# Modulated gated attention layer followed by a two-choice mixture of experts

A Trainium2 kernel in raw Bass, and a series of changes to it. Each change is traced through the code, then its result is given.

The kernel runs 4096 tokens as eight units of 512 through normalisation, gated attention and routing, with each compute engine walking the steps of `order()` in its own instruction stream. Routed rows are scattered to `to_experts` in DRAM, and 72 blocks of 128 rows then pass through four slots: the tensor engine does the two layers, the scalar engine the Gelu, the vector engine the copies, weights and scaling. The Pool queue scatters each finished block to `from_experts`, from which the last loop gathers both choices per token, adds them, gates them and adds the residual. All order between engines and DMAs comes from explicit semaphores, several of which the Pool queue raises at the start so that the first uses of a slot pass.

## The inputs

The reference program's inputs, by name, type and shape:

~~~text
L0_attn_x: float32 [2, 2048, 128]
L0_attn_ln1_w: float32 [128]
L0_attn_ln1_b: float32 [128]
L0_attn_Wqk: float32 [32, 128]
L0_attn_bqk: float32 [32]
L0_attn_Wv: float32 [256, 128]
L0_attn_bv: float32 [256]
L0_attn_Wg: float32 [256, 128]
L0_attn_bg: float32 [256]
L0_attn_Wo: float32 [128, 256]
L0_attn_bo: float32 [128]
L0_attn_ln2_w: float32 [128]
L0_attn_ln2_b: float32 [128]
L0_attn_gamma: float32 [4, 32]
L0_attn_beta: float32 [4, 32]
L0_attn_pos_emb: float32 [65]
L0_ffn_router_w: float32 [8, 128]
L0_ffn_w1: float32 [8, 128, 512]
L0_ffn_w2: float32 [8, 512, 128]
L0_c: float32 [2, 128]
L0_wmod: float32 [128, 768]
~~~

## The kernel

This version passes the check below. Parts that the changes do not touch are left out, as marked.

~~~python
from contextlib import ExitStack
import concourse.bass as bass
from concourse import mybir
F32 = mybir.dt.float32
BF16 = mybir.dt.bfloat16
I32 = mybir.dt.int32
U32 = mybir.dt.uint32
ALU = mybir.AluOpType
ACT = mybir.ActivationFunctionType
AX = mybir.AxisListType
P = 128
B, N, D = 2, 2048, 128
QK, H = 32, 256
G = 64
NH = 4
E, F, K = 8, 512, 2
T = 4
UT = T * P
UB = N // UT
U = B * UB
NT = B * N // P
CAP = int(1.25 * B * N / E * K)
EB = H // P
FB = F // P
VQ = H + QK
EPS = 1e-5
PITCH = 2 * CAP + P
SPARE = E * PITCH
SLOTS = 4
NB = -(-(K * B * N // P + E) // SLOTS) * SLOTS
ROW = D + 4
NOWHERE = 1 << 20
C_ID, C_TRI, C_COS = 0, P, 2 * P
C_SIN = C_COS + N // P * QK
C_EXP = C_SIN + N // P * QK
C_TOK = C_EXP + E
C_BLK = C_TOK + NT
C_BASE = C_BLK + NB
C_LEN = C_BASE + E
R_VQ, R_GAM, R_BET, R_BO, R_W2, R_B2 = 0, VQ, VQ + P, VQ + 2 * P, VQ + 3 * P, VQ + 4 * P
R_LEN = VQ + 5 * P
# ... lines 42 to 103 left out
def build(nc, x, consts, rows, cols, bias, c_t, w_mod, w_vq, w_g, w_o, w_r, w_1, w_2, out):
    with ExitStack() as ctx:
        def sb(name, shape, dt=F32):
            return ctx.enter_context(nc.sbuf_tensor(name, shape, dt))
        def sem(name):
            return ctx.enter_context(nc.semaphore(name))
        to_experts = nc.dram_tensor("to_experts", (SPARE + P, ROW), F32, kind="Internal").ap()
        from_experts = nc.dram_tensor("from_experts", (K * B * N, D), F32, kind="Internal").ap()
        X = sb("X", [P, NT, D])
# ... lines 113 to 189 left out
        blk_r = sb("blk_r", [P, NB])
        blk_ri = sb("blk_ri", [P, NB], I32)
        own_e = sb("own_e", [P, SLOTS])
        is_first = sb("is_first", [P, SLOTS])
        weight = sb("weight", [P, SLOTS])
        dest = sb("dest", [P, SLOTS], U32)
        w1_b = heads[:].rearrange("p a t h d -> p a (t h d)")
        hid = qk0[:].rearrange("p a t d -> p a (t d)")
        xb = xn[:].rearrange("p a t d -> p (a t d)")[:, 0:SLOTS * ROW].rearrange("p (s r) -> p s r", s=SLOTS)
        xT = zT[:, 0, 0:2 * P].rearrange("p (s t) -> p s t", s=2)
        yb = y[:].rearrange("p a t d -> p (a t) d")
        cmp = headsT[:].rearrange("p a t -> p (a t)")[:, 0:NB * E].rearrange("p (b e) -> p b e", e=E)
        sel = qk0T[:].rearrange("p a t -> p (a t)")[:, 0:NB * E].rearrange("p (b e) -> p b e", e=E)
        ys_lo = vq[:].rearrange("p g t v -> p (g t v)")[:, 0:U // 2 * T * K * D].rearrange(
            "p (u t k d) -> p u t k d", u=U // 2, t=T, k=K)
        ys_hi = gate[:].rearrange("p g e t -> p (g e t)").rearrange("p (u t k d) -> p u t k d", u=U // 2, t=T, k=K)
        ys = [ys_lo[:, u] if u < U // 2 else ys_hi[:, u - U // 2] for u in range(U)]
        bank = [ctx.enter_context(nc.psum_tensor(f"bank{i}", [P, 512], F32)) for i in range(8)]
        p_turn, p_v, p_gate, p_h, p_lkv, p_route = bank[0], bank[1:3], bank[3], bank[4:6], bank[6], bank[7]
# ... lines 209 to 211 left out
        p_total = p_route[:, 2 * P:2 * P + K * E].rearrange("p (k e) -> p k e", k=K)
        p_x, p_hid, p_y = bank[0:2], bank[2:4], bank[4:6]
        const_in = sem("const_in"); mod_in = sem("mod_in"); proj_in = sem("proj_in"); late_in = sem("late_in"); row_in = sem("row_in")
        x_in = [sem(f"x_in{u}") for u in range(U)]
        w1_in = sem("w1_in"); w2_in = sem("w2_in")
# ... lines 217 to 239 left out
        blocks_ready = sem("blocks_ready")
        block_in = [sem(f"block_in{k}") for k in range(SLOTS)]
        x_turned = sem("x_turned"); xT_ready = sem("xT_ready"); w1_ready = sem("w1_ready")
        hid_done = sem("hid_done"); hid_ready = sem("hid_ready"); y_done = sem("y_done")
        meta_step = sem("meta_step"); meta_ready = sem("meta_ready"); y_scaled = sem("y_scaled")
        y_out = [sem(f"y_out{k}") for k in range(SLOTS)]
        y_in = [sem(f"y_in{u}") for u in range(U)]
        taken = sem("taken"); fin_step = sem("fin_step"); fin_ready = sem("fin_ready"); stored = sem("stored")
        block = ctx.enter_context(nc.Block())
        def after(eng, s, value):
            if value > 0:
                eng.wait_ge(s, value)
        def tiles(u):
            return X[:, T * u:T * u + T, :]
        def features(u):
            return hx[:, T * u:T * u + T, 0:D]
        def blocks(eng, step):
            with eng.Fori(0, NB // SLOTS) as i:
                for k in range(SLOTS):
                    step(i * SLOTS + k, k, i)
        @block.sync
        def _(sp):
            sp.dma_start(X[:, 0:T, :], x[0]).then_inc(x_in[0], 16)
            sp.dma_start(cT[:], c_t).then_inc(mod_in, 16)
            sp.dma_start(wmod_s[:], w_mod).then_inc(mod_in, 16)
            sp.dma_start(X[:, T:2 * T, :], x[1]).then_inc(x_in[1], 16)
            sp.dma_start(row[:], rows.partition_broadcast(P)).then_inc(row_in, 16)
            sp.dma_start(con[:], consts).then_inc(const_in, 16)
            sp.dma_start(col[:], cols).then_inc(proj_in, 16)
            sp.dma_start(wvq_s[:], w_vq).then_inc(proj_in, 16)
            sp.dma_start(wg_s[:], w_g).then_inc(proj_in, 16)
            for u in range(2, U):
                sp.dma_start(tiles(u), x[u]).then_inc(x_in[u], 16)
                if u == 2:
                    sp.dma_start(wo_s[:], w_o).then_inc(late_in, 16)
                    sp.dma_start(wr_s[:], w_r).then_inc(late_in, 16)
                    sp.dma_start(bias_s[:], bias).then_inc(late_in, 16)
            sp.dma_start(w1_s[:], w_1).then_inc(w1_in, 16)
            sp.dma_start(w2_s[:], w_2).then_inc(w2_in, 16)
            sp.wait_ge(padded, 2)
            sp.dma_start(from_experts.rearrange("(p n) d -> p n d", p=P),
                         pad[:, 0:D].unsqueeze(1).to_broadcast([P, K * B * N // P, D])).then_inc(cleared, 16)
            sp.dma_start(to_experts[SPARE:SPARE + P, :], pad[:]).then_inc(pads_out, 16)
            sp.wait_ge(pads_known, 1)
            for e in range(E):
                at = sp.value_load(pad_row[0:1, e:e + 1], min_val=0, max_val=SPARE - P)
                sp.dma_start(to_experts[bass.ds(at, P), :], pad[:]).then_inc(pads_out, 16)
            sp.wait_ge(pads_out, 16 * (E + 1))
            sp.wait_ge(scattered, 16 * K * NT)
            sp.wait_ge(blocks_ready, 1)
            def load(j, k, i):
                sp.wait_ge(meta_ready, j + 1)
                sp.wait_ge(x_turned, j + 1)
                at = sp.value_load(blk_ri[0:1, bass.ds(j, 1)], min_val=0, max_val=SPARE)
                sp.dma_start(xb[:, k, :], to_experts[bass.ds(at, P), :]).then_inc(block_in[k], 16)
            blocks(sp, load)
            for k in range(SLOTS):
                sp.wait_ge(y_out[k], 16 * (NB // SLOTS))
            for u in range(U):
                src = from_experts[K * UT * u:K * UT * (u + 1), :].rearrange("(t p k) d -> p t (k d)", p=P, k=K)
                sp.dma_start(ys[u].rearrange("p t k d -> p t (k d)"), src).then_inc(y_in[u], 16)
            for u in range(U):
                sp.wait_ge(fin_ready, u + 1)
                sp.dma_start(out[u], tiles(u)).then_inc(stored, 16)
            sp.wait_ge(stored, 16 * U)
        @block.gpsimd
        def _(pool):
            for s, n in ((meta_ready, SLOTS), (x_turned, SLOTS), (xT_ready, 2), (hid_ready, 2), (hid_done, 2),
                         (y_scaled, 2), (y_done, 2)):
                pool.sem_inc(s, n)
            pool.memset(half[:], -0.5).then_inc(halved, 1)
            pool.memset(pad[:], 0.0).then_inc(padded, 1)
            pool.memset(qk0[:], 0.0).then_inc(zeroed, 1)
            pool.memset(lkv[:], 0.0).then_inc(zeroed, 1)
            pool.memset(att[:], 0.0).then_inc(zeroed, 1)
            pool.memset(ones16[:], 1.0).then_inc(zeroed, 1)
            pool.memset(before[:, 0], 0.0).then_inc(zeroed, 1)
            pool.wait_ge(halved, 1)
            pool.wait_ge(padded, 1)
            pool.memset(pad[:, D:D + 1], float(NOWHERE)).then_inc(padded, 1)
            def inverse_root(i, u):
                pool.wait_ge(var_ready[i], u + 1)
                pool.tensor_tensor(rstd[:, i, u % 2, :], var[:, i, u % 2, :], half[:], ALU.pow)\
                    .then_inc(rstd_ready[i], 1)
                if i < 2:
                    pool.wait_ge(rstd_ready[i], u + 1)
                    pool.tensor_tensor(nmr[:, i, u % 2, :], minus[:, i, u % 2, :], rstd[:, i, u % 2, :], ALU.mult)\
                        .then_inc(nmr_ready[i], 1)
            def modulate(buf, b, scale, shift, ready, step, done, u):
                pool.wait_ge(ready, u + 1)
                pool.wait_ge(mod_done, 1)
                pool.tensor_tensor(buf, buf, mod[:, b, scale:scale + 1, :].to_broadcast([P, T, D]), ALU.mult)\
                    .then_inc(step, 1)
                pool.wait_ge(step, u + 1)
                pool.tensor_tensor(buf, buf, mod[:, b, shift:shift + 1, :].to_broadcast([P, T, D]), ALU.add)\
                    .then_inc(done, 1)
            def scatter(u):
                pool.wait_ge(rows_ready, u + 1)
                for t in range(T):
                    for k in range(K):
                        pool.indirect_dma_start(
                            out=to_experts, out_offset=bass.IndirectOffsetOnAxis(ap=target[:, u, t, k:k + 1], axis=0),
                            in_=hx[:, T * u + t, :], in_offset=None, bounds_check=SPARE - 1, oob_is_err=False)\
                            .then_inc(scattered, 16)
            for step, u in order():
# ... lines 345 to 360 left out
                    pool.tensor_tensor(yn[:, u % 2], yn[:, u % 2], ln2w[:, b:b + 1, :].to_broadcast([P, T, D]),
                                       ALU.mult).then_inc(x2_step, 1)
                    pool.wait_ge(x2_step, min(UB * (b + 1), u + 3) + u + 1)
                    pool.tensor_tensor(tiles(u), tiles(u), yn[:, u % 2], ALU.add).then_inc(x2_ready, 1)
                elif step == "stats_x2":
                    inverse_root(3, u)
                elif step == "norm_x2":
                    modulate(features(u), b, 4, 3, h2n_ready, h2_half, h2_ready, u)
                elif step == "places":
                    scatter(u)
            def scatter_block(j, k, i):
                pool.wait_ge(y_scaled, j + 1 + 2)
                pool.sem_inc(taken, 1)
                pool.indirect_dma_start(
                    out=from_experts, out_offset=bass.IndirectOffsetOnAxis(ap=dest[:, k:k + 1], axis=0),
                    in_=yb[:, k, :], in_offset=None, bounds_check=K * B * N - 1, oob_is_err=False)\
                    .then_inc(y_out[k], 16)
            pool.wait_ge(cleared, 16)
            blocks(pool, scatter_block)
        @block.scalar
        def _(act):
            act.wait_ge(mod_in, 32)
            act.activation(sc[:], cT[:], ACT.Silu).then_inc(c_silu, 1)
            def normalise(i, dst, src, u, done):
                act.wait_ge(nmr_ready[i], u + 1)
                for t in range(T):
                    last = act.activation(dst[:, t, :], src[:, t, :], ACT.Identity, bias=nmr[:, i, u % 2, t:t + 1],
                                          scale=rstd[:, i, u % 2, t:t + 1])
                last.then_inc(done, 1)
            def project(u):
                act.wait_ge(z_turned, u + 1)
                after(act, gate_done, EB * (u - 1))
                act.activation(zT[:, u % 2, :], p_turn[:, :], ACT.Identity, bias=col[:, 1:2], scale=col[:, 0:1])\
                    .then_inc(zt_ready, 1)
                for e in range(EB):
                    act.wait_ge(gate_done, EB * u + e + 1)
                    after(act, go_ready, u - UB + 1)
                    act.activation(gate[:, u % UB, e, :], p_gate[:, :], ACT.Silu, bias=col[:, 2 + e:3 + e])\
                        .then_inc(gate_ready, 1)
            def turn_heads(u):
                act.wait_ge(heads_turned, u + 1)
                after(act, po_done, u - UB + 1)
                act.activation(headsT[:, u % UB, :], p_h[0][:, :], ACT.Copy)
                act.activation(qk0T[:, u % UB, :], p_h[1][:, :], ACT.Copy).then_inc(t_ready, 1)
            act.wait_ge(proj_in, 48)
            for step, u in order():
                if step == "norm_x":
                    after(act, z_ready, u - 1)
                    normalise(0, xn[:, u % 2], tiles(u), u, xn_ready)
                elif step == "norm_u":
                    after(act, z_turned, u - UB + 1)
                    normalise(1, z[:, u % UB], xn[:, u % 2], u, z_ready)
                elif step == "project":
                    project(u)
                elif step == "values":
                    act.wait_ge(vq_biased, T * (u + 1))
                    act.activation(vq[:, u % UB], vq[:, u % UB], ACT.Silu).then_inc(vq_ready, 1)
                elif step == "turn_heads":
                    turn_heads(u)
                elif step == "logits":
                    act.wait_ge(h2_turned, u + 1)
                    after(act, logits_done, u)
                    act.activation(h2T[:, :], p_turn[:, :], ACT.Copy).then_inc(h2t_ready, 1)
                elif step == "places":
                    act.wait_ge(gap_ready, u + 1)
                    act.activation(lean[:, u % 2, :], gap[:, u % 2, :], ACT.Tanh, scale=0.5).then_inc(lean_ready, 1)
            def gelu(j, k, i):
                act.wait_ge(hid_done, j + 1 + 2)
                act.wait_ge(y_done, j + 1)
                act.activation(hid[:, k % 2, :], p_hid[k % 2][:, :], ACT.Gelu).then_inc(hid_ready, 1)
            blocks(act, gelu)
        @block.vector
        def _(dve):
            dve.wait_ge(c_silu, 1)
            dve.tensor_copy(c_rep[:], sc[:, :].unsqueeze(2).to_broadcast([P, B, P])).then_inc(c_spread, 1)
            def mod_vectors():
# ... lines 437 to 444 left out
                dve.wait_ge(mod_step, 5)
                dve.tensor_scalar(mod[:, :, 1::3, :], mod[:, :, 1::3, :], 1.0, None, ALU.add).then_inc(mod_done, 1)
                dve.tensor_scalar(mtmp[:, :, :, 0, :], mod[:, :, 2::3, :], 0.0, 2.0, ALU.is_ge, ALU.mult)
                for b in range(B):
# ... lines 449 to 451 left out
                dve.wait_ge(mod_step, 6)
                dve.tensor_scalar(mtmp[:, :, :, 1, :], mtmp[:, :, :, 1, :], 0.25, None, ALU.max).then_inc(mod_step, 1)
                dve.wait_ge(mod_step, 7)
                for b in range(B):
# ... lines 456 to 464 left out
            def then_stat(ins):
                count["stat"] += 1
                ins.then_inc(stat_step, 1)
                dve.wait_ge(stat_step, count["stat"])
            def then_route(ins):
                count["route"] += 1
                ins.then_inc(route_step, 1)
                dve.wait_ge(route_step, count["route"])
            def variance(i, src, u):
                after(dve, (xn_ready, z_ready, yn_ready, h2n_ready)[i], u - 1)
                for t in range(T):
                    last = dve.bn_stats(stats[:, i, u % 2, t, :], src[:, t, :])
                then_stat(last)
                for t in range(T):
                    last = dve.bn_aggr(mv[:, i, u % 2, t, :], stats[:, i, u % 2, t, :])
                then_stat(last)
                if i < 2:
                    dve.tensor_scalar(minus[:, i, u % 2, :], mv[:, i, u % 2, :, 0], -1.0, None, ALU.mult)
                dve.tensor_scalar(var[:, i, u % 2, :], mv[:, i, u % 2, :, 1], EPS, None, ALU.add)\
                    .then_inc(var_ready[i], 1)
            def normalise(i, dst, src, u, done):
                dve.wait_ge(rstd_ready[i], u + 1)
                for t in range(T):
                    last = dve.tensor_scalar(dst[:, t, :], src[:, t, :], mv[:, i, u % 2, t, 0:1],
                                             rstd[:, i, u % 2, t:t + 1], ALU.subtract, ALU.mult)
                last.then_inc(done, 1)
            def bias_vq(u):
                after(dve, po_done, u - UB + 1)
                for t in range(T):
                    dve.wait_ge(vq_done, T * u + t + 1)
                    dve.tensor_tensor(vq[:, u % UB, t, :], p_v[t % 2][:, 0:VQ], row[:, R_VQ:R_VQ + VQ], ALU.add)\
                        .then_inc(vq_biased, 1)
            def make_heads(u):
# ... lines 498 to 505 left out
                R = QK // 2
# ... lines 507 to 520 left out
            def square_relu(u):
# ... lines 522 to 524 left out
                for a in range(2):
                    last = dve.scalar_tensor_tensor(
                        out=att1[G * a:G * a + G], scalar=1.0 / G,
                        in0=p_sc[G * a:G * a + G, :].rearrange("p (t i) -> p t i", t=T)[:, :, G * a:G * a + G],
                        in1=bias_s[G * a:G * a + G, :].unsqueeze(1).to_broadcast([G, T, G]),
                        op0=ALU.mult, op1=ALU.add)
                last.then_inc(scores_biased, 1)
# ... lines 532 to 537 left out
            def gated(u):
                dve.wait_ge(po_done, u + 1)
                dve.wait_ge(gate_ready, EB * (u + 1))
                after(dve, wo_done, u - 1)
                for e in range(EB):
                    last = dve.tensor_tensor(go[:, u % 2, e, :], p_po[e][:, :], gate[:, u % UB, e, :], ALU.mult)
                last.then_inc(go_ready, 1)
            def bias_out(u):
                dve.wait_ge(wo_done, u + 1)
                after(dve, yn_ready, u - 1)
                dve.tensor_tensor(y[:, u % 2], p_wo[:, :].rearrange("p (t d) -> p t d", t=T),
                                  row[:, R_BO:R_BO + D].unsqueeze(1).to_broadcast([P, T, D]), ALU.add)\
                    .then_inc(y_ready, 1)
                dve.wait_ge(y_ready, u + 1)
                variance(2, y[:, u % 2], u)
            def choose(u):
# ... lines 554 to 559 left out
                for t in range(T):
                    last = dve.max_index(top_i[:, s, t, :], top[:, s, t, :], p_logit[:, t, :])
                dve.tensor_tensor(gap[:, s, :], top[:, s, :, 1], top[:, s, :, 0], ALU.subtract).then_inc(gap_ready, 1)
                dve.wait_ge(gap_ready, u + 1)
                then_route(dve.tensor_copy(first_e[:, s], top_i[:, s, :, 0:K]))
# ... lines 565 to 575 left out
            def rows_of(u):
# ... lines 577 to 580 left out
                dve.tensor_scalar(far[:], place[:], float(CAP), float(NOWHERE), ALU.is_gt, ALU.mult)
                dve.tensor_scalar(side[:, :, 0], place[:, :, 0], -1.0, None, ALU.add)
                dve.tensor_scalar(side[:, :, 1], place[:, :, 1], -1.0, None, ALU.mult)
                then_route(dve.tensor_scalar(base[:], first_e[:, s], float(PITCH), float(CAP), ALU.mult, ALU.add))
                then_route(dve.tensor_tensor(base[:], base[:], side[:], ALU.add))
# ... lines 586 to 589 left out
                dve.tensor_scalar(mark[:, :, 1], lean[:, s, :], 0.5, 0.5, ALU.mult, ALU.add)
                dve.tensor_scalar(mark[:, :, 2], lean[:, s, :], -1.0, None, ALU.mult)
                dve.tensor_copy(mark[:, :, 3], first_e[:, s, :, 0]).then_inc(rows_ready, 1)
            dve.wait_ge(x_in[0], 16)
            for step, u in order():
# ... lines 595 to 609 left out
                elif step == "linear":
                    dve.wait_ge(lkv_done, UB * (u + 1))
                    dve.tensor_scalar(lkv[QK:2 * QK, u, :], p_lkv[QK:2 * QK, 0:H], 1.0 / N, None, ALU.mult)\
                        .then_inc(lkv_ready, 1)
                elif step == "scores":
# ... lines 615 to 631 left out
            dve.wait_ge(totalled, 1)
            then_route(dve.tensor_scalar(cnt[:], p_total, float(CAP), None, ALU.min))
            dve.memset(one_e[:], 1.0)
            dve.tensor_tensor(pad_row[:], expert_row, cnt[:, 0], ALU.add).then_inc(pads_known, 1)
            then_route(dve.tensor_tensor(cnt_all[:], cnt[:, 0], cnt[:, 1], ALU.add))
            then_route(dve.tensor_scalar(cnt_i[:], cnt_all[:], float(P - 1), None, ALU.add))
            then_route(dve.tensor_scalar(cnt_i[:], cnt_i[:], P.bit_length() - 1, None, ALU.logical_shift_right))
            then_route(dve.tensor_copy(cnt_all[:], cnt_i[:]))
            then_route(dve.tensor_tensor_scan(ends[:], one_e[:], cnt_all[:], 0.0, ALU.mult, ALU.add))
            then_route(dve.tensor_tensor(start_row[:], cnt_all[:], ends[:], ALU.subtract))
            then_route(dve.scalar_tensor_tensor(out=start_row[:], in0=start_row[:], scalar=float(P),
                                                in1=expert_row, op0=ALU.mult, op1=ALU.add))
            then_route(dve.tensor_tensor(start_row[:], start_row[:], cnt[:, 1], ALU.subtract))
            then_route(dve.tensor_scalar(blk_r[:], block_row, float(SPARE), 1.0 / P, ALU.add, ALU.mult))
            then_route(dve.tensor_tensor(cmp, ends[:].unsqueeze(1).to_broadcast([P, NB, E]),
                                         blk_r[:].unsqueeze(2).to_broadcast([P, NB, E]), ALU.is_le))
            then_route(dve.tensor_reduce(blk_e[:], cmp, AX.X, ALU.add))
            then_route(dve.tensor_tensor(sel, expert_no.unsqueeze(1).to_broadcast([P, NB, E]),
                                         blk_e[:].unsqueeze(2).to_broadcast([P, NB, E]), ALU.is_equal))
            then_route(dve.tensor_tensor(sel, sel, start_row[:].unsqueeze(1).to_broadcast([P, NB, E]), ALU.mult))
            dve.tensor_scalar(blk_ei[:], blk_e[:], float(E - 1), None, ALU.min)
            then_route(dve.tensor_reduce(blk_r[:], sel, AX.X, ALU.add))
            then_route(dve.scalar_tensor_tensor(out=cmp[:, :, 0], in0=blk_e[:], scalar=float(E), in1=block_row,
                                                op0=ALU.is_lt, op1=ALU.mult))
            then_route(dve.tensor_tensor(blk_r[:], blk_r[:], cmp[:, :, 0], ALU.add))
            dve.tensor_scalar(blk_ri[:], blk_r[:], float(SPARE), None, ALU.add).then_inc(blocks_ready, 1)
            dve.wait_ge(blocks_ready, 1)
            dve.wait_ge(w1_in, 16)
            regs = [dve.alloc_register(f"expert_of{k}") for k in range(SLOTS)]
            def expert_front(j, k):
                e = dve.snap(regs[k], min_val=0, max_val=E - 1)
                dve.wait_ge(hid_done, j + 1)
                dve.tensor_copy(w1_b[:, k % 2, :], w1_s[:, bass.ds(e, 1), :].rearrange("p e f -> p (e f)"))\
                    .then_inc(w1_ready, 1)
                dve.wait_ge(x_turned, j + 1 + SLOTS)
                dve.tensor_copy(xT[:, k % 2, :], p_x[k % 2][:, 0:P]).then_inc(xT_ready, 1)
            def meta(j, k, i, first=False):
                dve.wait_ge(block_in[k], 16 * i + 16)
                if not first:
                    dve.wait_ge(y_out[k], 16 * i)
                dve.tensor_tensor(is_first[:, k:k + 1], xb[:, k, D + 3:D + 4], blk_e[:, bass.ds(j, 1)],
                                  ALU.is_equal).then_inc(meta_step, 1)
                dve.wait_ge(meta_step, j + 1)
                dve.scalar_tensor_tensor(out=weight[:, k:k + 1], in0=is_first[:, k:k + 1],
                                         scalar=xb[:, k, D + 2:D + 3], in1=xb[:, k, D + 1:D + 2],
                                         op0=ALU.mult, op1=ALU.add)
                dve.tensor_tensor(dest[:, k:k + 1], xb[:, k, D:D + 1], is_first[:, k:k + 1], ALU.subtract)\
                    .then_inc(meta_ready, 1)
                dve.wait_ge(meta_ready, j + 1 + SLOTS)
            def scale_out(j, k):
                dve.wait_ge(y_done, j + 1 + 2)
                dve.tensor_scalar(yb[:, k, :], p_y[k % 2][:, 0:D], weight[:, k:k + 1], None, ALU.mult)\
                    .then_inc(y_scaled, 1)
            dve.load(regs, blk_ei[0:1, 0:SLOTS])
            for k in range(2):
                expert_front(k, k)
            def group(i, first=False):
                dve.load(regs, blk_ei[0:1, 2:2 + SLOTS] if first else blk_ei[0:1, bass.ds(i * SLOTS + 2, SLOTS)])
                for k in range(SLOTS):
                    j = i * SLOTS + k
                    expert_front(j + 2, k)
                    meta(j, k, i, first)
                    scale_out(j, k)
            group(0, first=True)
            with dve.Fori(1, NB // SLOTS - 1) as i:
                group(i)
            dve.load(regs, blk_ei[0:1, NB - SLOTS:NB])
            for k in range(SLOTS):
                j = NB - SLOTS + k
                if k + 2 < SLOTS:
                    expert_front(j + 2, k + 2)
                meta(j, k, NB // SLOTS - 1)
                scale_out(j, k)
            for u in range(U):
                dve.wait_ge(y_in[u], 16)
                dve.tensor_tensor(ys[u][:, :, 0, :], ys[u][:, :, 0, :], ys[u][:, :, 1, :], ALU.add).then_inc(fin_step, 1)
                dve.wait_ge(fin_step, 2 * u + 1)
                dve.tensor_tensor(ys[u][:, :, 0, :], ys[u][:, :, 0, :],
                                  mod[:, u // UB, 5:6, :].to_broadcast([P, T, D]), ALU.mult).then_inc(fin_step, 1)
                dve.wait_ge(fin_step, 2 * u + 2)
                dve.tensor_tensor(tiles(u), tiles(u), ys[u][:, :, 0, :], ALU.add).then_inc(fin_ready, 1)
        @block.tensor
        def _(pe):
            pe.wait_ge(c_spread, 1)
            pe.wait_ge(mod_in, 32)
            for b in range(B):
                for j in range(2):
                    pe.matmul(bank[1 + 3 * b + j][:, 0:3 * D], c_rep[:, b, :], wmod_s[:, 3 * D * j:3 * D * (j + 1)],
                              start=True, stop=True).then_inc(mod_step, 1)
            pe.wait_ge(const_in, 16)
            pe.wait_ge(proj_in, 48)
            pe.wait_ge(mod_step, 5)
            n = dict.fromkeys(("project", "turn_heads", "scores", "attend", "project_out", "logits"), 0)
            def project(u):
                pe.wait_ge(z_ready, u + 1)
                after(pe, zt_ready, u)
                after(pe, h2t_ready, n["logits"])
                for t in range(T):
                    last = pe.transpose(p_turn[:, P * t:P * t + P], z[:, u % UB, t, :], ident)
                last.then_inc(z_turned, 1)
                pe.wait_ge(zt_ready, u + 1)
                after(pe, y_ready, n["project_out"])
                for e in range(EB):
                    after(pe, gate_ready, EB * u + e)
                    pe.matmul(p_gate[:, :], wg_s[:, P * e:P * e + P], zT[:, u % 2, :], start=True, stop=True)\
                        .then_inc(gate_done, 1)
                    for t in range(2 * e, 2 * e + 2):
                        after(pe, vq_biased, T * u + t - 1)
                        pe.matmul(p_v[t % 2][:, 0:VQ], zT[:, u % 2, P * t:P * t + P], wvq_s[:], start=True, stop=True)\
                            .then_inc(vq_done, 1)
            def turn_heads(u):
                pe.wait_ge(heads_ready, u + 1)
                after(pe, t_ready, u)
                after(pe, go_ready, n["attend"])
                after(pe, scores_biased, n["scores"])
                for t in range(T):
                    pe.transpose(p_h[0][:, P * t:P * t + P], heads[:, u % 2, t].rearrange("p h d -> p (h d)"), ident)
                    last = pe.transpose(p_h[1][:, P * t:P * t + P], qk0[:, u % 2, t, :], ident)
                last.then_inc(heads_turned, 1)
                for t in range(T):
                    last = pe.matmul(p_lkv[QK:2 * QK, 0:H], heads[:, u % 2, t, 3, :], vq[:, u % UB, t, 0:H],
                                     start=(u % UB == 0 and t == 0), stop=(u % UB == UB - 1 and t == T - 1))
                last.then_inc(lkv_done, 1)
            def scores(u):
                pe.wait_ge(t_ready, u + 1)
                pe.wait_ge(late_in, 48)
                pe.wait_ge(lkv_ready, u // UB + 1)
                after(pe, scores_biased, u)
                for t in range(T):
                    last = pe.matmul(p_sc[:, P * t:P * t + P], qk0T[:, u % UB, P * t:P * t + P],
                                     headsT[:, u % UB, P * t:P * t + P], start=True, stop=True)
                last.then_inc(scores_done, 1)
            def attend(u):
                b = u // UB
                pe.wait_ge(t_ready, n["turn_heads"])
                after(pe, go_ready, u)
                pe.wait_ge(att_ready, u + 1)
                for e in range(EB):
                    for t in range(T):
                        tile = p_po[e][:, P * t:P * t + P]
                        pe.matmul(tile, lkv[:, b, P * e:P * e + P], headsT[:, u % UB, P * t:P * t + P],
                                  start=True, stop=False)
                        last = pe.matmul(tile, vq[:, u % UB, t, P * e:P * e + P], att[:, u % 2, t, :],
                                         start=False, stop=True)
                last.then_inc(po_done, 1)
            def project_out(u):
                pe.wait_ge(go_ready, u + 1)
                after(pe, gate_ready, EB * n["project"])
                after(pe, y_ready, u)
                for t in range(T):
                    for e in range(EB):
                        last = pe.matmul(p_wo[:, P * t:P * t + P], go[:, u % 2, e, P * t:P * t + P], wo_s[:, e, :],
                                         start=(e == 0), stop=(e == EB - 1))
                last.then_inc(wo_done, 1)
            def logits(u):
                pe.wait_ge(h2_ready, u + 1)
                after(pe, zt_ready, n["project"])
                after(pe, h2t_ready, u)
                for t in range(T):
                    last = pe.transpose(p_turn[:, P * t:P * t + P], hx[:, T * u + t, 0:D], ident)
                last.then_inc(h2_turned, 1)
                pe.wait_ge(h2t_ready, u + 1)
                after(pe, rows_ready, u)
                for t in range(T):
                    last = pe.matmul(p_logit[:, t, :], h2T[:, P * t:P * t + P], wr_s[:], start=True, stop=True)
                last.then_inc(logits_done, 1)
            def places(u):
                pe.wait_ge(oh_ready, u + 1)
                pe.wait_ge(tri_ready, 1)
                flat = p_route[:, P:P + T * K * E]
                pe.matmul(flat, ones16[:], before[:, T * u:T * u + T].rearrange("p t k e -> p (t k e)"),
                          start=True, stop=False)
                pe.matmul(flat, tri16[:], oh[:, u % 2].rearrange("p t k e -> p (t k e)"),
                          start=False, stop=True).then_inc(counted, 1)
            for step, u in order():
                if step == "project":
# ... lines 808 to 823 left out
            pe.matmul(p_route[:, 2 * P:2 * P + K * E], ones16[:], before[:, NT].rearrange("p k e -> p (k e)"),
                      start=True, stop=True).then_inc(totalled, 1)
            pe.wait_ge(w2_in, 16)
            pe.wait_ge(blocks_ready, 1)
            regs = [pe.alloc_register(f"expert_of{k}") for k in range(SLOTS)]
            def turn_x(j, k, loads):
                pe.wait_ge(block_in[k], 16 * loads)
                pe.wait_ge(xT_ready, j + 1)
                pe.transpose(p_x[k % 2][:, 0:P], xb[:, k, 0:D], ident).then_inc(x_turned, 1)
            def first_layer(j, k):
                pe.wait_ge(xT_ready, j + 1 + 2)
                pe.wait_ge(w1_ready, j + 1)
                pe.wait_ge(hid_ready, j + 1)
                for f in range(FB):
                    last = pe.matmul(p_hid[k % 2][:, P * f:P * f + P], w1_b[:, k % 2, P * f:P * f + P], xT[:, k % 2, :],
                                     start=True, stop=True)
                last.then_inc(hid_done, 1)
            def second_layer(j, k, e):
                pe.wait_ge(hid_ready, j + 1 + 2)
                pe.wait_ge(y_scaled, j + 1)
                for f in range(FB):
                    last = pe.matmul(p_y[k % 2][:, 0:D], hid[:, k % 2, P * f:P * f + P],
                                     w2_s[:, bass.ds(e, 1), f, :].rearrange("p e d -> p (e d)"),
                                     start=(f == 0), stop=(f == FB - 1))
                last.then_inc(y_done, 1)
            turn_x(0, 0, 1)
            first_layer(0, 0)
# ... lines 851 to 868 left out
def kernel(**inputs):
# ... lines 870 to 874 left out
    def at(name):
        return a["L0_attn_" + name]
# ... lines 877 to 882 left out
    consts = np.concatenate([np.eye(P), np.triu(np.ones((P, P))), cos, sin, np.tile(np.arange(E), (P, 1)),
                             2 * token + 1, np.tile(np.arange(NB) * P - SPARE, (P, 1)),
                             np.tile(np.arange(E) * PITCH + CAP, (P, 1))], 1).astype(np.float32)
# ... lines 886 to 907 left out
    args = [nc.dram_tensor(k, v.shape, mb.dt.from_np(v.dtype), kind="ExternalInput").ap() for k, v in arrays.items()]
    out = nc.dram_tensor("out", (U, P, T, D), mb.dt.float32, kind="ExternalOutput").ap()
# ... lines 910 to 913 left out
~~~

## The check

Each version is built for the chip and then run in the instruction-level simulator with its race detector on. The run must end, and the outputs must be finite and agree with the reference within bounds. A version can fail by a data race (a PSUM bank conflict among them), a semaphore race, a deadlock, NaN or inf, wrong values, a read of memory that it has not written, or a refusal by the build. The simulator fills memory that was never written with NaN and refuses most reads of bytes that still belong to an earlier tile.

## Change 1, to the kernel above

~~~diff
--- before.py
+++ after.py
@@ -754,7 +754,6 @@
                 last.then_inc(lkv_done, 1)
             def scores(u):
                 pe.wait_ge(t_ready, u + 1)
-                pe.wait_ge(late_in, 48)
                 pe.wait_ge(lkv_ready, u // UB + 1)
                 after(pe, scores_biased, u)
                 for t in range(T):
~~~

The change removes the tensor engine's wait on `late_in` from `scores`, leaving the loads of `wo_s`, `wr_s` and `bias_s` as they were. Two things are to be checked: whether `wo_s` and `wr_s` are known to have landed before `project_out` and `logits` read them, and whether `bias_s` is known to have landed before the vector engine's `scalar_tensor_tensor` in `square_relu` reads it.

SP issues the loads of `wo_s`, `wr_s` and `bias_s` in the trip `u == 2`, and the load of `tiles(3)` in the next. That tile has 128 partitions. By the Trainium skill's page "DMA: Bandwidth & Descriptors" such a DMA runs on all 16 engines, and each engine's increment lands only after every earlier write of that engine. So `x_in[3]` at 16 also means that the three earlier loads have landed.

`project_out(0)` needs `go_ready`, hence `po_done` from `attend(0)`, which reads `lkv`. The vector engine fills `lkv` after `dve.wait_ge(lkv_done, UB * (u + 1))`, a count of 4, and the fourth comes from unit 3's `vq`, computed from `tiles(3)`. `wo_s` is therefore in place, and so is `wr_s`, since `logits(0)` works on what `project_out(0)` produced.

The `scalar_tensor_tensor` reads `p_sc`, which `scores(0)` writes. `scores(0)` keeps `pe.wait_ge(lkv_ready, u // UB + 1)`, here 1, so the same chain puts `bias_s` ahead of its reader.

Verdict: it passes the check.

Result: the version passed the check.

## Change 2, to the kernel above

~~~diff
--- before.py
+++ after.py
@@ -665,10 +665,9 @@
                     .then_inc(w1_ready, 1)
                 dve.wait_ge(x_turned, j + 1 + SLOTS)
                 dve.tensor_copy(xT[:, k % 2, :], p_x[k % 2][:, 0:P]).then_inc(xT_ready, 1)
-            def meta(j, k, i, first=False):
+            def meta(j, k, i):
                 dve.wait_ge(block_in[k], 16 * i + 16)
-                if not first:
-                    dve.wait_ge(y_out[k], 16 * i)
+                dve.wait_ge(y_out[k], 16 * i)
                 dve.tensor_tensor(is_first[:, k:k + 1], xb[:, k, D + 3:D + 4], blk_e[:, bass.ds(j, 1)],
                                   ALU.is_equal).then_inc(meta_step, 1)
                 dve.wait_ge(meta_step, j + 1)
@@ -685,16 +684,13 @@
             dve.load(regs, blk_ei[0:1, 0:SLOTS])
             for k in range(2):
                 expert_front(k, k)
-            def group(i, first=False):
-                dve.load(regs, blk_ei[0:1, 2:2 + SLOTS] if first else blk_ei[0:1, bass.ds(i * SLOTS + 2, SLOTS)])
+            with dve.Fori(0, NB // SLOTS - 1) as i:
+                dve.load(regs, blk_ei[0:1, bass.ds(i * SLOTS + 2, SLOTS)])
                 for k in range(SLOTS):
                     j = i * SLOTS + k
                     expert_front(j + 2, k)
-                    meta(j, k, i, first)
+                    meta(j, k, i)
                     scale_out(j, k)
-            group(0, first=True)
-            with dve.Fori(1, NB // SLOTS - 1) as i:
-                group(i)
             dve.load(regs, blk_ei[0:1, NB - SLOTS:NB])
             for k in range(SLOTS):
                 j = NB - SLOTS + k
~~~

The change folds the separately written first group of expert blocks into the vector engine's `Fori`, which now starts at 0 and always waits on `y_out[k]` in `meta`. Two things are to be checked: whether the `y_out[k]` wait for `16 * i` is legal and passes when `i` is 0, and whether the `regs` load at `i * SLOTS + 2` gives each `expert_front` its block's expert.

In the loop `16 * i` is computed from the loop register, as are the values that `load` already waits for inside `blocks`. `y_out[k]` counts from 0 and gains 16 with each scatter from slot `k`. At `i` = 0 the wait asks for 0 and passes at once. At a later `i` at most `i` scatters can have been issued from the slot, because the next needs the `y_scaled` that this block has yet to raise. The wait for `16 * i` therefore means that all `i` of them are done.

`NB` is 72, so the loop makes 17 trips, 0 to 16. The prologue loads `blk_ei` 0 to 3 and serves blocks 0 and 1. Trip `i` loads entries `4i + 2` to `4i + 5`, and `expert_front(j + 2, k)` with `j = 4i + k` uses `regs[k]`, entry `4i + 2 + k`: its own block. Trip 0 loads entries 2 to 5, trip 16 entries 66 to 69. The tail loads 68 to 71 and serves blocks 70 and 71 from `regs[2]` and `regs[3]`, so all 72 blocks get their expert once.

Verdict: it passes the check.

Result: the version passed the check.

## Change 3, on top of change 1

~~~diff
--- before.py
+++ after.py
@@ -271,9 +271,9 @@
             for u in range(2, U):
                 sp.dma_start(tiles(u), x[u]).then_inc(x_in[u], 16)
                 if u == 2:
-                    sp.dma_start(wo_s[:], w_o).then_inc(late_in, 16)
-                    sp.dma_start(wr_s[:], w_r).then_inc(late_in, 16)
-                    sp.dma_start(bias_s[:], bias).then_inc(late_in, 16)
+                    sp.dma_start(wo_s[:], w_o).then_inc(proj_in, 16)
+                    sp.dma_start(wr_s[:], w_r).then_inc(proj_in, 16)
+                    sp.dma_start(bias_s[:], bias).then_inc(proj_in, 16)
             sp.dma_start(w1_s[:], w_1).then_inc(w1_in, 16)
             sp.dma_start(w2_s[:], w_2).then_inc(w2_in, 16)
             sp.wait_ge(padded, 2)
@@ -294,7 +294,7 @@
                 sp.dma_start(xb[:, k, :], to_experts[bass.ds(at, P), :]).then_inc(block_in[k], 16)
             blocks(sp, load)
             for k in range(SLOTS):
-                sp.wait_ge(y_out[k], 16 * (NB // SLOTS))
+                sp.wait_ge(y_out[k], 16 * (NB // SLOTS + 1))
             for u in range(U):
                 src = from_experts[K * UT * u:K * UT * (u + 1), :].rearrange("(t p k) d -> p t (k d)", p=P, k=K)
                 sp.dma_start(ys[u].rearrange("p t k d -> p t (k d)"), src).then_inc(y_in[u], 16)
@@ -304,6 +304,8 @@
             sp.wait_ge(stored, 16 * U)
         @block.gpsimd
         def _(pool):
+            for k in range(SLOTS):
+                pool.sem_inc(y_out[k], 16)
             for s, n in ((meta_ready, SLOTS), (x_turned, SLOTS), (xT_ready, 2), (hid_ready, 2), (hid_done, 2),
                          (y_scaled, 2), (y_done, 2)):
                 pool.sem_inc(s, n)
@@ -370,7 +372,6 @@
                     scatter(u)
             def scatter_block(j, k, i):
                 pool.wait_ge(y_scaled, j + 1 + 2)
-                pool.sem_inc(taken, 1)
                 pool.indirect_dma_start(
                     out=from_experts, out_offset=bass.IndirectOffsetOnAxis(ap=dest[:, k:k + 1], axis=0),
                     in_=yb[:, k, :], in_offset=None, bounds_check=K * B * N - 1, oob_is_err=False)\
~~~

The change counts the `wo_s`, `wr_s` and `bias_s` loads on `proj_in`, starts each `y_out[k]` at 16 with a raised final wait, and drops the `taken` increment. Two things are to be checked: whether the `proj_in` waits for 48 guarantee every load their engines then read, and whether `meta`'s wait for `16 * i` on `y_out[k]` guarantees the slot's previous scatter has finished.

SP issues `col`, `wvq_s` and `wg_s`, each adding 16 to `proj_in`, and then, with no wait between, `wo_s`, `wr_s` and `bias_s`, which now add another 48 to it. The scalar engine still has `act.wait_ge(proj_in, 48)`. By the Trainium skill's page "DMA: Bandwidth & Descriptors" each of a DMA's 16 engines posts its own increment, and the engines finish independently. Fourteen engines with three increments, one with four and one with two also make 48, while the last engine's share of `wg_s` is missing. Either set of loads can satisfy the wait, so it no longer proves that the first three have landed. The tensor engine's `pe.wait_ge(proj_in, 48)` is weakened in the same way.

`y_out[k]` now starts at 16, while `meta` still waits for `16 * i`. After `i - 1` scatters the count is already `16 * i`, so `dest` and `yb` can be rewritten under the slot's previous scatter. That second fault belongs to the expert phase; the scalar wait precedes the `order()` steps and is met first.

Verdict: it fails with a semaphore race.

Result: the version failed with a semaphore race.

~~~text
SemaphoreRace: Activation (I-811) waits for semaphore $102 proj_in >= 48, which can be met by SP (I-58) (incremented it to 16), SP (I-59) (incremented it to 32), SP (I-60) (incremented it to 48) and also by SP (I-62) (incremented it to 64), SP (I-63) (incremented it to 80), SP (I-64) (incremented it to 96): on hardware the wait may pass after either.
~~~

## Change 4, on top of change 2

~~~diff
--- before.py
+++ after.py
@@ -271,9 +271,9 @@
             for u in range(2, U):
                 sp.dma_start(tiles(u), x[u]).then_inc(x_in[u], 16)
                 if u == 2:
-                    sp.dma_start(wo_s[:], w_o).then_inc(late_in, 16)
-                    sp.dma_start(wr_s[:], w_r).then_inc(late_in, 16)
-                    sp.dma_start(bias_s[:], bias).then_inc(late_in, 16)
+                    sp.dma_start(wo_s[:], w_o).then_inc(proj_in, 16)
+                    sp.dma_start(wr_s[:], w_r).then_inc(proj_in, 16)
+                    sp.dma_start(bias_s[:], bias).then_inc(proj_in, 16)
             sp.dma_start(w1_s[:], w_1).then_inc(w1_in, 16)
             sp.dma_start(w2_s[:], w_2).then_inc(w2_in, 16)
             sp.wait_ge(padded, 2)
@@ -294,7 +294,7 @@
                 sp.dma_start(xb[:, k, :], to_experts[bass.ds(at, P), :]).then_inc(block_in[k], 16)
             blocks(sp, load)
             for k in range(SLOTS):
-                sp.wait_ge(y_out[k], 16 * (NB // SLOTS))
+                sp.wait_ge(y_out[k], 16 * (NB // SLOTS + 1))
             for u in range(U):
                 src = from_experts[K * UT * u:K * UT * (u + 1), :].rearrange("(t p k) d -> p t (k d)", p=P, k=K)
                 sp.dma_start(ys[u].rearrange("p t k d -> p t (k d)"), src).then_inc(y_in[u], 16)
@@ -304,6 +304,8 @@
             sp.wait_ge(stored, 16 * U)
         @block.gpsimd
         def _(pool):
+            for k in range(SLOTS):
+                pool.sem_inc(y_out[k], 16)
             for s, n in ((meta_ready, SLOTS), (x_turned, SLOTS), (xT_ready, 2), (hid_ready, 2), (hid_done, 2),
                          (y_scaled, 2), (y_done, 2)):
                 pool.sem_inc(s, n)
@@ -658,46 +660,30 @@
             dve.wait_ge(blocks_ready, 1)
             dve.wait_ge(w1_in, 16)
             regs = [dve.alloc_register(f"expert_of{k}") for k in range(SLOTS)]
-            def expert_front(j, k):
-                e = dve.snap(regs[k], min_val=0, max_val=E - 1)
-                dve.wait_ge(hid_done, j + 1)
-                dve.tensor_copy(w1_b[:, k % 2, :], w1_s[:, bass.ds(e, 1), :].rearrange("p e f -> p (e f)"))\
-                    .then_inc(w1_ready, 1)
-                dve.wait_ge(x_turned, j + 1 + SLOTS)
-                dve.tensor_copy(xT[:, k % 2, :], p_x[k % 2][:, 0:P]).then_inc(xT_ready, 1)
-            def meta(j, k, i):
-                dve.wait_ge(block_in[k], 16 * i + 16)
-                dve.wait_ge(y_out[k], 16 * i)
-                dve.tensor_tensor(is_first[:, k:k + 1], xb[:, k, D + 3:D + 4], blk_e[:, bass.ds(j, 1)],
-                                  ALU.is_equal).then_inc(meta_step, 1)
-                dve.wait_ge(meta_step, j + 1)
-                dve.scalar_tensor_tensor(out=weight[:, k:k + 1], in0=is_first[:, k:k + 1],
-                                         scalar=xb[:, k, D + 2:D + 3], in1=xb[:, k, D + 1:D + 2],
-                                         op0=ALU.mult, op1=ALU.add)
-                dve.tensor_tensor(dest[:, k:k + 1], xb[:, k, D:D + 1], is_first[:, k:k + 1], ALU.subtract)\
-                    .then_inc(meta_ready, 1)
-                dve.wait_ge(meta_ready, j + 1 + SLOTS)
-            def scale_out(j, k):
-                dve.wait_ge(y_done, j + 1 + 2)
-                dve.tensor_scalar(yb[:, k, :], p_y[k % 2][:, 0:D], weight[:, k:k + 1], None, ALU.mult)\
-                    .then_inc(y_scaled, 1)
-            dve.load(regs, blk_ei[0:1, 0:SLOTS])
-            for k in range(2):
-                expert_front(k, k)
-            with dve.Fori(0, NB // SLOTS - 1) as i:
-                dve.load(regs, blk_ei[0:1, bass.ds(i * SLOTS + 2, SLOTS)])
+            with dve.Fori(0, NB // SLOTS) as i:
+                dve.load(regs, blk_ei[0:1, bass.ts(i, SLOTS)])
                 for k in range(SLOTS):
                     j = i * SLOTS + k
-                    expert_front(j + 2, k)
-                    meta(j, k, i)
-                    scale_out(j, k)
-            dve.load(regs, blk_ei[0:1, NB - SLOTS:NB])
-            for k in range(SLOTS):
-                j = NB - SLOTS + k
-                if k + 2 < SLOTS:
-                    expert_front(j + 2, k + 2)
-                meta(j, k, NB // SLOTS - 1)
-                scale_out(j, k)
+                    e = dve.snap(regs[k], min_val=0, max_val=E - 1)
+                    dve.wait_ge(hid_done, j + 1)
+                    dve.tensor_copy(w1_b[:, k % 2, :], w1_s[:, bass.ds(e, 1), :].rearrange("p e f -> p (e f)"))\
+                        .then_inc(w1_ready, 1)
+                    dve.wait_ge(x_turned, j + 1 + SLOTS)
+                    dve.tensor_copy(xT[:, k % 2, :], p_x[k % 2][:, 0:P]).then_inc(xT_ready, 1)
+                    dve.wait_ge(block_in[k], 16 * i + 16)
+                    dve.wait_ge(y_out[k], 16 * i + 16)
+                    dve.tensor_tensor(is_first[:, k:k + 1], xb[:, k, D + 3:D + 4], blk_e[:, bass.ds(j, 1)],
+                                      ALU.is_equal).then_inc(meta_step, 1)
+                    dve.wait_ge(meta_step, j + 1)
+                    dve.scalar_tensor_tensor(out=weight[:, k:k + 1], in0=is_first[:, k:k + 1],
+                                             scalar=xb[:, k, D + 2:D + 3], in1=xb[:, k, D + 1:D + 2],
+                                             op0=ALU.mult, op1=ALU.add)
+                    dve.tensor_tensor(dest[:, k:k + 1], xb[:, k, D:D + 1], is_first[:, k:k + 1], ALU.subtract)\
+                        .then_inc(meta_ready, 1)
+                    dve.wait_ge(meta_ready, j + 1 + SLOTS)
+                    dve.wait_ge(y_done, j + 1 + 2)
+                    dve.tensor_scalar(yb[:, k, :], p_y[k % 2][:, 0:D], weight[:, k:k + 1], None, ALU.mult)\
+                        .then_inc(y_scaled, 1)
             for u in range(U):
                 dve.wait_ge(y_in[u], 16)
                 dve.tensor_tensor(ys[u][:, :, 0, :], ys[u][:, :, 0, :], ys[u][:, :, 1, :], ALU.add).then_inc(fin_step, 1)
@@ -715,7 +701,7 @@
                     pe.matmul(bank[1 + 3 * b + j][:, 0:3 * D], c_rep[:, b, :], wmod_s[:, 3 * D * j:3 * D * (j + 1)],
                               start=True, stop=True).then_inc(mod_step, 1)
             pe.wait_ge(const_in, 16)
-            pe.wait_ge(proj_in, 48)
+            pe.wait_ge(proj_in, 96)
             pe.wait_ge(mod_step, 5)
             n = dict.fromkeys(("project", "turn_heads", "scores", "attend", "project_out", "logits"), 0)
             def project(u):
@@ -750,7 +736,6 @@
                 last.then_inc(lkv_done, 1)
             def scores(u):
                 pe.wait_ge(t_ready, u + 1)
-                pe.wait_ge(late_in, 48)
                 pe.wait_ge(lkv_ready, u // UB + 1)
                 after(pe, scores_biased, u)
                 for t in range(T):
~~~

The change makes the vector engine's expert work one loop handling each block start to finish, pre-increments `y_out[k]`, and moves the late loads onto `proj_in`. Two things are to be checked: whether the tensor engine can raise `y_done` for a block before needing the next block's `xT_ready` and `w1_ready`, and whether the scalar engine's `proj_in` wait for 48 guarantees that `col` has landed.

In the new loop the vector engine raises `w1_ready` and `xT_ready` for block `j` and then waits for `y_done` at `j + 3` before touching block `j + 1`. `second_layer(j)` raises `y_done`, and its chain through `first_layer(j)` and `gelu` needs no copy made for a later block. `first_layer(j + 1)` needs `xT_ready` at `j + 4`, so `second_layer(j)` has to come before it. This demand arises only after `blocks_ready`; the second place is reached earlier.

`proj_in` is now raised by six loads, `col`, `wvq_s`, `wg_s`, `wo_s`, `wr_s` and `bias_s`, 96 in all, which SP issues without a wait between them. The tensor engine's wait was raised to 96, but `act.wait_ge(proj_in, 48)` was not. Increments of the last three loads can count towards its 48 while a share of `col` is in flight, so the wait fits two sets of loads: a semaphore race. A chip would not be harmed here: the scalar engine reads `col` only in `project`, after `z_turned`, which the tensor engine raises behind its wait for 96.

Verdict: it fails with a semaphore race.

Result: the version failed with a semaphore race.

~~~text
SemaphoreRace: Activation (I-815) waits for semaphore $102 proj_in >= 48, which can be met by SP (I-58) (incremented it to 16), SP (I-59) (incremented it to 32), SP (I-60) (incremented it to 48) and also by SP (I-62) (incremented it to 64), SP (I-63) (incremented it to 80), SP (I-64) (incremented it to 96): on hardware the wait may pass after either.
~~~
